# A change to a kernel

A Trainium2 kernel in raw Bass. Each change is traced through the code before it is run; then its result is given, and at the end why.

## The inputs

The reference program's inputs, by name, type and shape:

~~~text
x: float32 [4, 256, 256]
fside_BxS2xS2_0: float32 [4, 256, 256]
ctx_1024: float32 [4, 256, 128]
L0_attn_w_kv_a: float32 [256, 320]
L0_attn_q_a_gamma: float32 [192]
L0_attn_w_qb: float32 [192, 3072]
L0_attn_kv_a_gamma: float32 [64]
L0_attn_w_kvb: float32 [64, 4096]
L0_attn_w_o: float32 [2048, 256]
L0_ffn_router_w: float32 [32, 256]
L0_ffn_e_bias: float32 [32]
L0_ffn_W_gate: float32 [32, 256, 128]
L0_ffn_W_up: float32 [32, 256, 128]
L0_ffn_W_down: float32 [32, 128, 256]
L0_ffn_shared_gate: float32 [256, 256]
L0_ffn_shared_up: float32 [256, 256]
L0_ffn_shared_down: float32 [256, 256]
~~~

## The kernel

This version passes the check below. Parts that the changes do not touch are left out, as marked.

~~~python
from contextlib import ExitStack
import concourse.bass as bass
from concourse import mybir
ALU = mybir.AluOpType
ACT = mybir.ActivationFunctionType
AX = mybir.AxisListType
F32 = mybir.dt.float32
BF16 = mybir.dt.bfloat16
U32 = mybir.dt.uint32
P = 128
B, S, D = 4, 256, 256
NT = B * S // P
NJ = S // P
KD = D // P
NH, DN, DR, DV, QL, KL = 16, 128, 64, 128, 192, 64
DQK = KL + DR
# ... lines 17 to 22 stand in the diff
SLOTS = E * CAP
NS = SLOTS // P
XG = 4
NG_E = E // XG
XR = 64
NPAIR = E // 2
# ... lines 29 to 31 left out
MIXED = (5, 6, 7)
FINISH = ("combine", 0), ("mix", 5), ("combine", 1), ("mix", 6), ("combine", 2), ("combine", 3), ("mix", 7), (
    "combine", 4)
I = 128
WE = 2 * KD * I + D
NVEC = QL + KL + E
NFOLD = QL + 2 * KL + D
SM_SCALE = 1.0 / float(DN + DR) ** 0.5
# ... lines 40 to 52 stand in the diff
CROSS_AND_ROUTE = (
    ("x_stats", 0), ("x_norm", 2), ("x_T", 4), ("x_smooth", 2), ("x_scale", 1), ("x_back", 4),
    ("x_qscale", 1), ("x_round", 2), ("x_qT", 4), ("x_mm", 3), ("x_tanh", 1), ("x_gate", 1), ("x_smooth2", 2),
# ... lines 56 to 63 stand in the diff
FILL = (
    ("x_stats", ("r_groups", 2)), ("x_norm", ("r_best", 2)), ("x_T", ("r_choose", 2)),
# ... lines 66 to 74 left out
def plan():
# ... lines 76 to 83 stand in the diff
        places[at - 4].append(("ln1_stats", b))
        places[at - 2].append(("ln1_norm", b))
        for t in (2 * b, 2 * b + 1):
# ... lines 87 to 94 stand in the diff
        places[4 * NH * b + (WX_AT if b else WX_FIRST)].append(("wx", b))
        if b == B - 1:
            break
        at = 4 * NH * (b + 1) + Y_AT
# ... lines 99 to 105 left out
        for kind, gap in CROSS_AND_ROUTE:
            at += gap if b < B - 2 else min(gap, 3)
            if b == B - 2 and kind.startswith("scatter"):
                break
# ... lines 110 to 116 stand in the diff
            elif what == "scores":
                steps.append(("scores", hn))
            elif what == "norm" and hn >= 1:
                steps.append(("norm", hn - 1))
            elif what == "probsT" and hn >= 3:
# ... lines 122 to 131 stand in the diff
    steps += [("norm", NHU - 1), ("probsT", NHU - 3), ("y_first", 2 * b), ("probsT", NHU - 2),
              ("pv", NHU // 2 - 2), ("y_first", 2 * b + 1), ("probsT", NHU - 1)]
    steps += [step for step in left[:n] if step[0] != "r_logit"] + [("pv", NHU // 2 - 1), ("tail",)]
# ... lines 135 to 139 left out
    for kind, _ in CROSS_AND_ROUTE:
# ... lines 141 to 162 left out
    steps += [("gather", t) for t in range(NT) if t not in MIXED]
    steps += FINISH
    return steps
# ... lines 166 to 172 stand in the diff
    "s_gate": [("sg", 1)], "s_up": [("su", 1)], "s_down": [("sd", 1)],
# ... lines 174 to 176 left out
class Ring:
    def __init__(self, steps):
        self.at = {}
        filled, emptied, n = [0] * NBANK, [0] * NBANK, 0
        ring = list(range(NBANK))
        self.before_attention = None
        for step in steps:
            if step[0] == "attention":
# ... lines 185 to 201 stand in the diff
    y_dram = nc.dram_tensor("expert_out", (E * XR, D), F32, kind="Internal").ap()
    with ExitStack() as stack:
        def sb(name, shape, dt=F32):
            return stack.enter_context(nc.sbuf_tensor(name, shape, dt))
        def sem(name):
            return stack.enter_context(nc.semaphore(name))
        psum = stack.enter_context(nc.psum_tensor("psum", [P, NBANK, 512], F32))
        ps_pt = psum[:, BANK_PT, :]
        ps_o = psum[:, BANK_O, :]
        cst = sb("consts", [P, NCONST])
# ... lines 212 to 217 left out
        vec = sb("vectors", [P, NVEC])
        gam_q, gam_kv, bias_e = vec[:, 0:QL], vec[:, QL:QL + KL], vec[:, QL + KL:]
# ... lines 220 to 225 left out
        reg_b = sb("region_b", [P, 8192])
        reg_c = sb("region_c", [P, 4096])
        reg_g = sb("region_g", [P, 4096])
        reg_h = sb("region_h", [P, 4096])
# ... lines 230 to 242 stand in the diff
        def ybuf(g):
            o = (NS * D + g * 2 * D) % (NG_E * 2 * D)
            return reg_h[:, o:o + 2 * D]
# ... lines 246 to 254 left out
        def gate_up_of(e):
            return home(e)[:, 0:2 * KD * I].rearrange("p (k m) -> p k m", k=KD)
        def down_of(e):
# ... lines 258 to 264 stand in the diff
        act_s = reg_t[:, 1024:2048].rearrange("p (u k t) -> p u k t", u=2, k=2)
        th = reg_t[:, 2048:3072].rearrange("p (u q) -> p u q", u=4)
        hE = reg_r[:, 0:512].rearrange("p (u q) -> p u q", u=2)
        hET = reg_r[:, 512:1024].rearrange("p (u q) -> p u q", u=2)
        hn_f = reg_r[:, 0:512].rearrange("p (j d) -> p j d", j=NJ)
# ... lines 270 to 276 stand in the diff
        meta = reg_r[:, 1024 + NLATE:1024 + NLATE + 9 * NPAIR].rearrange("p (i m) -> p i m", i=NPAIR)
        wsel = reg_r[:, 1600:1600 + 5 * NPAIR].rearrange("p (m i) -> p m i", m=5)
        onehot = reg_b[:, 2048:8192].rearrange("p (i t) -> p i t", i=NPAIR)
        zeros = reg_g[:, 3584:4096]
        ssq = sb("sum_squares", [P, NT, 2])
# ... lines 282 to 289 stand in the diff
        stats = sb("bn_stats", [P, 2, 6])
        mv = sb("mean_var", [P, 3, NT, 2])
# ... lines 292 to 303 left out
        sc = sb("scores", [P, 3, NJ * E])
# ... lines 305 to 313 left out
        scat = sb("slot_scatter", [P, NT, TOPK], U32)
# ... lines 315 to 335 stand in the diff
        block = stack.enter_context(nc.Block())
        def c_(o, n):
            return cst[:, o:o + n]
        ident = c_(C_ID, P)
        masks = c_(C_MASK, 2 * P)
        def bank(item):
            return psum[:, ring.at[item][0], :]
        def wait_empty(eng, item):
            k, before, _, _ = ring.at[item]
            if before:
                eng.wait_ge(bank_emptied[k], before)
        def wait_filled(eng, item):
            k, _, filled, _ = ring.at[item]
            eng.wait_ge(bank_filled[k], filled)
        def wait_emptied(eng, item):
            k, _, _, after = ring.at[item]
            eng.wait_ge(bank_emptied[k], after)
        def fills(ins, item):
            ins.then_inc(bank_filled[ring.at[item][0]], 1)
        def empties(ins, item):
            ins.then_inc(bank_emptied[ring.at[item][0]], 1)
        step_no = {}
        for step in steps:
            kind = "ln" if step[0] in ("ln1_stats", "x_stats", "r_stats") else step[0]
            step_no[step] = sum(1 for k in step_no.values() if k[0] == kind), kind
# ... lines 361 to 386 stand in the diff
            sp.dma_start(cxT[:], ctx_t).then_inc(ld["cx"], 16)
            sp.dma_start(rwT[:], router_t).then_inc(ld["rw"], 16)
            sp.dma_start(shT[:], shared_t).then_inc(ld["sh"], 16)
            sp.wait_ge(sg["zeros_ready"], 1)
            xz = xp_dram.rearrange("(p a) d -> p (a d)", p=P)
# ... lines 392 to 409 stand in the diff
            sp.dma_start(late, consts[:, NCONST:NCONST + NLATE]).then_inc(ld["late"], 16)
            for b in range(B):
                sp.wait_ge(scattered[b], 16 * NJ * TOPK)
# ... lines 413 to 417 left out
            for side in range(2):
                sp.dma_start(meta[side * XR:side * XR + CAP], slots[side, :, :, W_TOK:]).then_inc(ld["meta"], 16)
            yv = y_dram.rearrange("(i p) d -> p i d", p=P)
            def store_outputs(i):
                wait_emptied(sp, ("dn", i))
                sp.dma_start(yv[:, 2 * i:2 * i + 2, :], ybuf(i).rearrange("p (i d) -> p i d", i=2)
                             ).then_inc(y_stored[i], 16)
            for e in range(NHOME, E):
                if (e - NHOME) % XG == 0:
                    wait_filled(sp, ("dn", (e - NHOME) // XG))
# ... lines 428 to 433 left out
            for i, (_, t) in enumerate(FINISH):
                sp.wait_ge(sg["combined"], i + 1)
                sp.dma_start(ov[:, t, :], xres[:, t, :]).then_inc(sg["out_stored"], 16)
            sp.wait_ge(sg["out_stored"], 16 * NT)
        @block.tensor
        def _(pe):
            def mm(out_, lhsT, rhs, first=True, last=True):
                return nc.tensor.matmul(out_, lhsT, rhs, start=first, stop=last)
# ... lines 442 to 445 left out
            def turn(out_, in_, idn=None):
                return nc.tensor.transpose(out_, in_, ident if idn is None else idn)
            def bf(item):
                return bank(item).bitcast(BF16)
            for step in steps:
                kind, a = step[0], step[1:]
                if kind == "setup":
                    pe.wait_ge(ld["consts"], 16)
                elif kind == "hT":
                    t, = a
                    pe.wait_ge(sg["h_ready"], nth("ln1_stats", t // NJ) + 1)
# ... lines 457 to 460 left out
                elif kind == "fused":
                    t, = a
                    if t == 0:
                        pe.wait_ge(ld["wkva"], 16)
# ... lines 465 to 470 left out
                elif kind == "latT":
                    t, = a
# ... lines 473 to 480 stand in the diff
                    wait_empty(pe, step)
                    for i in range(2):
                        w = folded(2 * p + i)
                        wkT = w[:, QL:QL + KL]
                        mm_halves(bank(step)[:, i * KL:(i + 1) * KL], w[:, 0:P], wkT)
                        mm(bank(step)[0:64, 128 + i * KL:128 + (i + 1) * KL], w[:, P:QL], wkT)
                    for i in range(2):
# ... lines 488 to 514 stand in the diff
                    b, n = hn // NH, hn % NH
# ... lines 516 to 530 stand in the diff
                    if hn >= 1:
# ... lines 532 to 535 left out
                elif kind == "pv":
# ... lines 537 to 539 left out
                    if pr % 2 == 0 and pr:
# ... lines 541 to 550 stand in the diff
                    pe.wait_ge(sg["exp_done"], NHU)
                    pe.wait_ge(sg["probsT_copied"], NHU)
                    pe.wait_ge(sg["heads_copied"], NHU // GH)
# ... lines 554 to 566 left out
                elif kind == "x_T":
                    b, = a
                    item = ("xT", b)
                    pe.wait_ge(sg["h_ready"], nth("x_stats", b) + 1)
# ... lines 571 to 576 left out
                elif kind == "x_back":
                    b, = a
                    for item, src in ((("xs", b), xsT), (("ws", b), wsT)):
                        if item[0] == "xs":
                            wait_emptied(pe, ("xT", b))
                        else:
                            pe.wait_ge(sg["scaledT_w"], b + 1)
# ... lines 584 to 589 left out
                elif kind == "x_qT":
                    b, = a
                    item = ("xqT", b)
                    if b == 0:
                        pe.wait_ge(sg["consts_ready"], 1)
                    pe.wait_ge(sg["q_ready"], b + 1)
# ... lines 596 to 736 left out
                elif kind == "mix":
                    t, = a
                    pe.wait_ge(sg["onehot_ready"], NPAIR)
                    wait_emptied(pe, ("dn", NG_E - 1))
                    wait_empty(pe, step)
                    c0 = MIXED.index(t) * P
# ... lines 743 to 753 left out
                elif kind == "down":
# ... lines 755 to 758 left out
                    for pair in range(XG // 2):
                        for side in range(2):
                            e = g * XG + 2 * pair + side
                            c0 = pair * P + side * XR
# ... lines 763 to 766 left out
        def _(act):
            def copy(out_, in_, scale=1.0):
                return nc.scalar.activation(out_, in_, ACT.Copy, scale=scale)
            for step in steps:
                kind, a = step[0], step[1:]
                if kind == "hT":
                    t, = a
                    wait_filled(act, step)
                    if t >= 2:
                        wait_filled(act, ("fused", t - 2))
                    empties(copy(hT_f[:, t % 2, :], bank(step)[:, 0:256]), step)
                elif kind == "fused":
                    t, = a
                    wait_filled(act, step)
                    if t >= 1:
                        act.wait_ge(sg["squares_ready"], t)
                        act.wait_ge(sg["lat_ready"], t)
# ... lines 784 to 789 left out
                elif kind == "latT":
                    t, = a
# ... lines 792 to 817 stand in the diff
                    pr = probs[:, hn % 4, :]
# ... lines 819 to 822 left out
                elif kind == "probsT" and a[0] % 2 != PT_DVE:
# ... lines 824 to 827 left out
                    copy(probsT[:, hn % 4, :], ps_pt[:, 0:384]).then_inc(sg["probsT_copied"], 1)
# ... lines 829 to 839 left out
                elif kind == "x_scale":
                    b, = a
                    act.wait_ge(sg["smooth_ready"], b + 1)
# ... lines 843 to 848 left out
                elif kind == "x_qscale":
                    b, = a
                    act.wait_ge(sg["inv_ready"], b + 1)
# ... lines 852 to 868 left out
                elif kind == "x_tanh":
                    b, = a
                    wait_emptied(act, ("h1", b))
                    nc.scalar.activation(gu[:, 2, :], gu[:, 0, :], ACT.Tanh, scale=0.5).then_inc(sg["gate_tanh"], 1)
# ... lines 873 to 939 left out
        def _(dve):
# ... lines 941 to 959 left out
            for step in steps:
                kind, a = step[0], step[1:]
                if kind == "setup":
                    v.memset(zeros, 0.0).then_inc(sg["zeros_ready"], 1)
                    link(v.memset(ones_bf[:], 1.0))
                elif kind == "ln1_stats":
                    b, = a
                    dve.wait_ge(ld[f"x{b}"], 16)
                    ln_stats(0, b)
                elif kind == "ln1_norm":
# ... lines 970 to 974 left out
                    if b == 0:
                        dve.wait_ge(ld["consts"], 16)
                        v.tensor_copy(id_bf[:], ident)
                        v.tensor_copy(tri_bf[:], c_(C_TRI, P)).then_inc(sg["consts_ready"], 1)
                elif kind == "latents":
                    t, = a
                    if t == 0:
                        dve.wait_ge(ld["vec"], 16)
                    dve.wait_ge(sg["rms_ready"], t + 1)
# ... lines 984 to 992 stand in the diff
                    kp = fused_s[:, QL + KL:QL + KL + DR]
                    o = (t % NJ) * DR
                    v.tensor_tensor(kr[:, 0, :], kp, c_(C_COS + o, DR), ALU.mult)
# ... lines 996 to 1026 stand in the diff
                    link(v.reciprocal(rsum[:, hn, :], sums[:, hn, :]))
                    pr = probs[:, hn % 4, :]
# ... lines 1029 to 1031 left out
                elif kind == "scores":
                    hn, = a
                    dve.wait_ge(sg["scores_ready"], hn + 1)
# ... lines 1035 to 1042 left out
                elif kind == "probsT":
                    hn, = a
                    if hn % 2 == PT_DVE:
# ... lines 1046 to 1048 left out
                        v.tensor_copy(probsT[:, hn % 4, :], ps_pt[:, 0:384]).then_inc(sg["probsT_copied"], 1)
                elif kind == "y_add":
# ... lines 1051 to 1054 left out
                    if t == NT - 1:
                        v.memset(xpT[:, :, SLOTS:], 0.0).then_inc(sg["padding_ready"], 1)
                elif kind == "wx":
                    b, = a
                    if b == 0:
                        dve.wait_ge(ld["fs"], 16)
                        dve.wait_ge(ld["cx"], 16)
# ... lines 1062 to 1112 left out
                    v.tensor_scalar(qb[:], qa, ROUND, ROUND, ALU.add, ALU.subtract).then_inc(sg["q_ready"], 1)
# ... lines 1114 to 1287 left out
                    empties(v.scalar_tensor_tensor(es[:, 1, :], es[:, 0, :], 1.0, bank(("sg", b)),
                                                   ALU.add, ALU.mult), ("sg", b))
# ... lines 1290 to 1320 left out
                elif kind == "slot_weights":
                    dve.wait_ge(ld["late"], 16)
                    dve.wait_ge(ld["meta"], 32)
# ... lines 1324 to 1330 left out
                elif kind == "onehot":
                    i, = a
                    if i == 0:
                        wait_filled(dve, ("dn", (SLOTS_A + SLOTS_B - 1) // XG))
                    v.tensor_scalar(onehot[:, i, :], late[:, NPAIR:], meta[:, i, 0:1], wsel[:, TOPK, i:i + 1],
                                    ALU.is_equal, ALU.mult).then_inc(sg["onehot_ready"], 1)
# ... lines 1337 to 1342 left out
                elif kind == "combine":
# ... lines 1344 to 1347 left out
                    for k in range(TOPK):
                        n = (t % 2) * TOPK + k
                        dve.wait_ge(gathered[n], 16 * (t // 2 + 1))
                        ins = v.scalar_tensor_tensor(xres[:, t, :], gbuf[:, n, :], wtok[:, t, k:k + 1],
# ... lines 1352 to 1356 left out
        def _(pool):
# ... lines 1358 to 1363 left out
            for step in steps:
                kind, a = step[0], step[1:]
                if kind == "setup":
# ... lines 1367 to 1375 stand in the diff
                    tt = slice(NJ * b, NJ * (b + 1))
                    pool.wait_ge(sg["ln_stats"], nth(*step) + 1)
# ... lines 1378 to 1380 left out
                elif kind == "fused":
                    t, = a
                    pool.wait_ge(sg["squares_ready"], t + 1)
                    link(g.tensor_scalar(weps[:, t, :], ssq[:, t, :], EPS_RMS, None, ALU.add))
# ... lines 1385 to 1395 stand in the diff
                    g.tensor_tensor(sm[:, b, 4:6], sm[:, b, 2:4], pos_half[:].broadcast_to([P, 2]), ALU.pow
                                    ).then_inc(sg["smooth_root"], 1)
# ... lines 1398 to 1419 left out
                elif kind == "gather":
                    t, = a
                    if t == 0:
                        pool.wait_ge(sg["gather_ready"], B)
# ... lines 1424 to 1427 left out
                    for k in range(TOPK):
                        n = (t % 2) * TOPK + k
                        g.indirect_dma_start(
                            out=gbuf[:, n, :], out_offset=None, in_=y_dram,
                            in_offset=bass.IndirectOffsetOnAxis(ap=gath[:, t, k:k + 1], axis=0),
# ... lines 1433 to 1439 stand in the diff
    c[:, C_TRI:C_TRI + P] = i[:, None] < i[None, :]
    freq = (1.0 / np.float32(10000.0) ** (np.arange(0, DR, 2, dtype=np.float32) / np.float32(DR))).astype(np.float32)
    for j in range(NJ):
        angle = (np.arange(P, dtype=np.float32) + np.float32(j * P))[:, None] * freq[None, :]
        cos, sin = np.cos(angle).astype(np.float32), np.sin(angle).astype(np.float32)
# ... lines 1445 to 1456 stand in the diff
    f = {n: np.asarray(a) for n, a in inputs.items()}
    wqb = f["L0_attn_w_qb"].reshape(QL, NH, DN + DR)
    wkvb = f["L0_attn_w_kvb"].reshape(KL, NH, 2 * DN)
    wo = f["L0_attn_w_o"].reshape(NH, P, D)
    fold = np.concatenate([wqb[:, :, 0:DN].transpose(2, 1, 0), wkvb[:, :, 0:DN].transpose(2, 1, 0),
                           wkvb[:, :, DN:].transpose(2, 1, 0), wo.transpose(1, 0, 2)], 2)
    tiled = lambda a, k: a.reshape((k, P) + a.shape[1:]).swapaxes(0, 1)
    gate, up, down = (f["L0_ffn_W_" + n] for n in ("gate", "up", "down"))
# ... lines 1465 to 1483 stand in the diff
    import numpy as _np
# ... lines 1485 to 1490 left out
    for name, a in given.items():
        arrays[f"in_{name}_dram"] = a
        args.append(nc.dram_tensor(f"in_{name}_dram", a.shape, _mybir.dt.from_np(a.dtype), kind="ExternalInput").ap())
    args.append(nc.dram_tensor("out_0_dram", (B, S, D), F32, kind="ExternalOutput").ap())
# ... lines 1495 to 1497 left out
~~~

## The check

Each version is built for the chip and then run in the instruction-level simulator with its race detector on. The run must end, and the outputs must be finite and agree with the reference within bounds. A version can fail by a data race, a semaphore race, a deadlock, NaN or inf, wrong values, a read of memory that it has not written, or a refusal by the build. The simulator fills memory that was never written with NaN and refuses most reads of bytes that still belong to an earlier tile.

## Change 1, to the kernel above

~~~diff
--- before.py
+++ after.py
@@ -17,6 +17,7 @@
 HC = 4
 GH = 4
 NHU = B * NH
+NCH = NHU // HC
 E, TOPK, NG, TKG = 32, 4, 8, 3
 EG = E // NG
 CAP = 40
@@ -40,13 +41,15 @@
 EPS_LN, EPS_RMS, EPS_Q, QMAX = 1e-5, 1e-6, 1e-6, 127.0
 ROUND = 12582912.0
 NOSLOT = 4096.0
-BANK_S, BANK_PT, BANK_O, BANK_Q, BANK_W = 0, 2, 3, 4, 5
+BANK_S, BANK_PT, BANK_O, BANK_R, BANK_W = 0, 2, 3, 4, 5
 NBANK = 8
 PT_DVE = 0
 C_ID, C_MASK, C_TRI, C_COS, C_SIN, C_I32, C_I8, C_SLOT0 = 0, 128, 384, 512, 640, 768, 800, 808
 C_TOKEN = 840
 NCONST = C_TOKEN + NT
+NROPE = 3 * S
 C_EXPERT, C_MIXED = NCONST, NCONST + NPAIR
+C_ROPE = C_MIXED + 128 * len(MIXED)
 NLATE = NPAIR + len(MIXED) * P
 SLOTS_A, SLOTS_B, SLOTS_C = 9, 10, 5
 NHOME = SLOTS_A + SLOTS_B + SLOTS_C
@@ -56,8 +59,8 @@
     ("x_scale2", 1), ("x_back2", 4), ("x_qscale2", 1), ("x_round2", 2), ("x_qT2", 4), ("x_mm2", 3),
     ("r_stats", 1), ("r_norm", 2), ("r_T", 4), ("r_logit", 3), ("r_groups", 1), ("r_best", 0),
     ("r_choose", 1), ("r_weights", 2), ("r_pos", 4), ("r_slots", 1)) + tuple((f"scatter{i}", 4) for i in range(NJ * TOPK))
-EVEN_SLOT = ("scores", 0, "norm", 1, "q", "probsT", 2, "qT", 3)
-ODD_SLOT = ("norm", "scores", "rope", 0, "probsT", 1, "pv", 2, 3)
+EVEN_SLOT = ("scores", 0, "norm", 1, "q_rope", "probsT", "rope", 2, 3)
+ODD_SLOT = ("norm", "scores", 0, "probsT", 1, "pv", 2, "q_latent", 3)
 Y_AT, WX_AT, WX_FIRST = 19, 55, 11
 PREP_AT = (4, 0), (5, 3), (6, 10), (7, 13)
 FRONT_AT, FRONT_GAPS, FRONT_NEXT = (6, 36, 50), (0, 2, 5, 8), 4
@@ -76,8 +79,7 @@
     places = [[] for _ in range(4 * NHU + 200)]
     steps = [("setup",), ("ln1_stats", 0), ("ln1_norm", 0), ("hT", 0), ("hT", 1), ("fused", 0), ("fused", 1),
              ("latents", 0), ("latents", 1), ("prepM", 0), ("latT", 0), ("prepM", 1), ("latT", 1),
-             ("q", 0, 0), ("rope", 0, 0), ("q", 1, 0), ("rope", 1, 0), ("prepM", 2), ("prepM", 3),
-             ("qT", 0, 0), ("qT", 1, 0), ("q", 0, 1), ("rope", 0, 1)]
+             ("q_rope", 0), ("rope", 0), ("q_latent", 0), ("prepM", 2), ("prepM", 3)]
     for p, at in PREP_AT:
         places[at].append(("prepM", p))
     for b, at in zip((1, 2, 3), FRONT_AT):
@@ -87,8 +89,6 @@
             for kind, gap in zip(("hT", "fused", "latents", "latT"), FRONT_GAPS):
                 places[at + gap].append((kind, t))
             at += FRONT_NEXT
-    units = [(NJ * b + j, c) for b in range(B) for c in range(NH // HC) for j in range(NJ)]
-    ahead = 3
     def late(kind, b):
         return ("scatter", b, int(kind[7:])) if kind.startswith("scatter") else (kind, b)
     for b in range(B):
@@ -110,7 +110,7 @@
             places[at].append(late(kind, b))
     steps += [("attention",)]
     for hn in range(NHU):
-        u = hn // 2 + ahead
+        u = hn // HC + 1
         for what in ODD_SLOT if hn % 2 else EVEN_SLOT:
             if what in (0, 1, 2, 3):
                 steps += places[4 * hn + what]
@@ -122,10 +122,8 @@
                 steps.append(("probsT", hn - 3))
             elif what == "pv" and hn >= 5:
                 steps.append(("pv", (hn - 5) // 2))
-            elif what in ("q", "rope") and u < len(units):
-                steps.append((what,) + units[u])
-            elif what == "qT" and u <= len(units):
-                steps.append(("qT",) + units[u - 1])
+            elif what in ("q_rope", "rope", "q_latent") and hn % HC < 2 and u < NCH:
+                steps.append((what, u))
     b = B - 1
     left = [step for place in places[4 * NHU:] for step in place]
     n = left.index(("r_groups", b - 1)) if ("r_groups", b - 1) in left else 0
@@ -166,7 +164,7 @@
 ITEMS = {
     "hT": [("hT", 1)], "fused": [("fused", 1)], "latT": [("latT", 1)],
     "prepM": [("prepM", 1)],
-    "q": [("q", 1)], "qT": [("qT", 1)], "y_first": [("y", 1)],
+    "q_rope": [("q_rope", 1)], "q_latent": [("q_latent", 1)], "y_first": [("y", 1)],
     "x_T": [("xT", 1)], "x_back": [("xs", 1), ("ws", 1)], "x_qT": [("xqT", 1), ("xb", 1)],
     "x_mm": [("h1", 1)], "x_back2": [("as", 1)], "x_qT2": [("aqT", 1), ("wb", 1)], "x_mm2": [("h2", 1)],
     "r_T": [("h3T", 1)], "r_logit": [("logit", 1)], "r_pos": [("pos", 1)],
@@ -185,17 +183,17 @@
                 self.before_attention = list(emptied)
                 ring = list(range(BANK_W, NBANK))
             elif step[0] == "tail":
-                ring = list(range(NBANK))
+                ring, n = list(range(NBANK)), 0
             for name, empties in ITEMS.get(step[0], []):
-                if name == "q" and self.before_attention:
-                    k = BANK_Q
+                if name == "q_rope" and self.before_attention:
+                    k = BANK_R
                 else:
                     k = ring[n % len(ring)]
                     n += 1
                 self.at[(name,) + step[1:]] = (k, emptied[k], filled[k] + 1, emptied[k] + empties)
                 filled[k] += 1
                 emptied[k] += empties
-def decoder_layer(nc, x, w_kv_a, vectors, fold, rope0, rope1, fside_t, ctx_t, router_t, shared_t, experts, consts, out):
+def decoder_layer(nc, x, w_kv_a, vectors, fold, rope0, rope1, rope_t, fside_t, ctx_t, router_t, shared_t, experts, consts, out):
     steps = plan()
     ring = Ring(steps)
     xp_dram = nc.dram_tensor("expert_rows", (SLOTS, XW), F32, kind="Internal").ap()
@@ -230,13 +228,18 @@
         def folded(h):
             c, o = h // HC, (h % HC) * NFOLD
             return reg_b[:, o:o + NFOLD] if c == NH // HC - 1 else reg_a[:, c * HC * NFOLD + o:c * HC * NFOLD + o + NFOLD]
-        qT = reg_b[:, 4096:6144].rearrange("p (c h t) -> p c h t", c=2, h=HC)
+        tables = reg_b[:, 2304:3072]
+        cos_t = tables[:, 0:S].rearrange("p (o t) -> p o t", o=1).broadcast_to([P, 2, S])
+        sin_t = tables[:, S:].rearrange("p (o t) -> p o t", o=2)
+        qT = reg_b[:, 3072:5120].rearrange("p (c h t) -> p c h t", c=2, h=HC)
+        kT2 = reg_b[:, 5120:6144].rearrange("p (b m) -> p b m", b=B)
+        rp = reg_b[:, 6144:7168].rearrange("p (u o t) -> p u o t", u=2, o=2)
+        rx = reg_b[:, 7168:8192].rearrange("p (u o t) -> p u o t", u=2, o=2)
         wf0 = reg_c[:, 0:2048].rearrange("p (c m) -> p c m", c=NH // HC)
-        wf1 = reg_c[:, 2048:4096].rearrange("p (c m) -> p c m", c=NH // HC)
+        wf1 = reg_c[:, 2048:3072].rearrange("p (c m) -> p c m", c=NH // HC)
         oT = reg_g[:, :].rearrange("p (b i t) -> p b i t", b=2, i=NH // 2)
         xpT = reg_g[:, 0:KD * (SLOTS + XR - CAP)].rearrange("p (k s) -> p k s", k=KD)
-        kv = reg_h[:, 0:1024].rearrange("p (t m) -> p t m", t=NT)
-        kT = reg_h[:, 1024:2048].rearrange("p (b m) -> p b m", b=B)
+        kT = reg_h[:, 0:1024].rearrange("p (b m) -> p b m", b=B)
         qn0 = reg_h[:, 2048:3072].rearrange("p (t m) -> p t m", t=NT)
         qn1 = reg_h[:, 3072:4096].rearrange("p (t m) -> p t m", t=NT)
         rows = reg_h[:, 0:NS * D].rearrange("p (i d) -> p i d", i=NS)
@@ -258,7 +261,6 @@
             return home(e)[:, 2 * KD * I:WE]
         reg_t = sb("region_t", [P, 3072])
         reg_r = sb("region_r", [P, 2048])
-        wkva = reg_b[:, 6144:6784].rearrange("p (k n) -> p k n", k=KD)
         probs = reg_t[:, 0:1536].rearrange("p (u q) -> p u q", u=4)
         probsT = reg_t[:, 1536:3072].rearrange("p (u q) -> p u q", u=4)
         es = reg_t[:, 0:1024].rearrange("p (u q) -> p u q", u=2)
@@ -270,7 +272,7 @@
         hT_f = reg_r[:, 512:1024].rearrange("p (i m) -> p i m", i=2)
         fused_s = reg_r[:, 1024:1344]
         sq = reg_r[:, 1408:1664]
-        qn = reg_r[:, 1664:1664 + 2 * QL].rearrange("p (i m) -> p i m", i=2)
+        qn = reg_c[:, 3072:3072 + 2 * (QL + KL)].rearrange("p (i m) -> p i m", i=2)
         qa = reg_r[:, 0:1024].rearrange("p (i d) -> p i d", i=4)
         gu = reg_r[:, 1024:2048].rearrange("p (i d) -> p i d", i=4)
         late = reg_r[:, 1024:1024 + NLATE]
@@ -282,8 +284,8 @@
         rrms = sb("rrms", [P, NT, 2])
         weps = sb("rms_eps", [P, NT, 2])
         kr = sb("k_rope_tmp", [P, 2, DR])
-        qs = sb("q_chunk", [P, 2, HC * DQK])
-        qr = sb("q_rope_tmp", [P, 2, HC * DR])
+        wkva = sb("w_kv_a", [P, KD, QL + KL + DR])
+        kv = sb("kv", [P, NT, DR + KL + DR])
         nmax = sb("neg_max", [P, NHU, 2])
         sums = sb("prob_sums", [P, NHU, NJ])
         rsum = sb("prob_rsums", [P, NHU, NJ])
@@ -315,21 +317,22 @@
         gath = sb("slot_gather", [P, NT, TOPK], U32)
         wtok = sb("token_weights", [P, NT, TOPK])
         gbuf = reg_b[:, 0:2048].rearrange("p (n d) -> p n d", n=8)
-        ld = {k: sem("ld_" + k) for k in ("consts", "x0", "x1", "x2", "x3", "wkva", "vec", "fs", "cx", "rw", "sh", "late", "meta")}
+        ld = {k: sem("ld_" + k) for k in ("consts", "x0", "x1", "x2", "x3", "wkva", "vec", "fs", "cx", "rw", "sh", "late", "meta", "tables")}
         ld_fold = [sem(f"ld_fold{c}") for c in range(NH // HC)]
         ld_rope_cols = sem("ld_rope_cols")
         ld_experts = [sem(f"ld_experts{g}") for g in range(E // XG)]
         ld_rows = [sem(f"ld_rows{i}") for i in range(NS // 2)]
         bank_filled = [sem(f"bank_filled{k}") for k in range(NBANK)]
         bank_emptied = [sem(f"bank_emptied{k}") for k in range(NBANK)]
-        names = """consts_ready halves_ready zeros_ready tail_rows_zero padding_ready meta_zeroed onehot_ready
+        names = """consts_ready halves_ready zeros_ready padding_ready meta_zeroed onehot_ready
             ln_stats ln_rstd h_ready squares_ready rms_ready lat_ready
             scores_ready max_ready exp_done probs_normed probsT_done probsT_copied heads_done heads_copied
-            rope_parts rope_added ratio_ready smooth_root smooth_ready scaledT_w inv_ready q_ready gate_tanh
+            rope_added ratio_ready smooth_root smooth_ready scaledT_w inv_ready q_ready gate_tanh
             ratio2_ready smooth_root2 smooth_ready2 scaledT_a scaledT_c inv2_ready q2_ready
             chosen_ready weights_ready slots_ready gather_ready shared_tanh xp_zeroed expert_tanh combined out_stored
             dve_chain pool_chain""".split()
         sg = {n: sem(n) for n in names}
+        rope_moved = [[sem(f"rope_moved{i}_{h}") for h in range(HC)] for i in range(2)]
         scattered = [sem(f"scattered{b}") for b in range(B)]
         y_stored = [sem(f"y_stored{g}") for g in range(NG_E)]
         gathered = [sem(f"gathered{i}") for i in range(8)]
@@ -361,26 +364,37 @@
             step_no[step] = (kind, step_no[step][0])
         def nth(*step):
             return step_no[step][1]
-        q_order = [step for step in steps if step[0] == "qT"]
         @block.sync
         def _(sp):
             def load_expert(e):
                 sp.dma_start(home(e), experts[:, e]).then_inc(ld_experts[e // XG], 16)
+            def move_rope(u):
+                sp.wait_ge(sg["rope_added"], u + 1)
+                if u >= 2:
+                    sp.wait_ge(sg["scores_ready"], HC * (u - 1))
+                for h in range(HC):
+                    for half in range(2):
+                        o = (KL if h % 2 == 0 else 0) + half * DR // 2
+                        sp.dma_start(qT[o:o + DR // 2, u % 2, h, :], rp[h * DR // 2:(h + 1) * DR // 2, u % 2, half, :]
+                                     ).then_inc(rope_moved[u % 2][h], 16)
             def load_fold(c):
                 n = HC * NFOLD
                 dst = reg_b[:, 0:n] if c == NH // HC - 1 else reg_a[:, c * n:(c + 1) * n]
                 sp.dma_start(dst, fold[:, c]).then_inc(ld_fold[c], 16)
             sp.dma_start(xres[:, 0:2, :], x[:, 0:2]).then_inc(ld["x0"], 16)
             sp.dma_start(cst[:], consts[:, 0:NCONST]).then_inc(ld["consts"], 16)
-            sp.dma_start(wkva, w_kv_a).then_inc(ld["wkva"], 16)
+            sp.dma_start(wkva[:], w_kv_a).then_inc(ld["wkva"], 16)
             sp.dma_start(vec[:], vectors).then_inc(ld["vec"], 16)
             load_fold(0)
             sp.dma_start(wf0[:, :, HC * KL:], rope0).then_inc(ld_rope_cols, 16)
-            sp.dma_start(wf1[0:KL, :, HC * KL:], rope1).then_inc(ld_rope_cols, 16)
+            for side in range(2):
+                sp.dma_start(wf1[side * KL:(side + 1) * KL, :, 2 * KL:], rope1[side]).then_inc(ld_rope_cols, 16)
+            sp.dma_start(tables, rope_t).then_inc(ld["tables"], 16)
             load_fold(1)
             sp.dma_start(xres[:, 2:4, :], x[:, 2:4]).then_inc(ld["x1"], 16)
             load_fold(2)
             load_fold(3)
+            move_rope(0)
             sp.dma_start(xres[:, 4:6, :], x[:, 4:6]).then_inc(ld["x2"], 16)
             sp.dma_start(xres[:, 6:8, :], x[:, 6:8]).then_inc(ld["x3"], 16)
             sp.dma_start(fsT[:], fside_t).then_inc(ld["fs"], 16)
@@ -392,18 +406,21 @@
             n = SLOTS * XW // P // NZ
             for i in range(NZ):
                 sp.dma_start(xz[:, n * i:n * (i + 1)], zeros[:, 0:n]).then_inc(sg["xp_zeroed"], 16)
+            move_rope(1)
             for p in range(NH // 2):
                 wait_emptied(sp, ("prepM", p))
-            for e in range(SLOTS_A + 5):
+            early = list(range(SLOTS_A + 3))
+            for u in range(2, NCH):
+                move_rope(u)
+                if early:
+                    load_expert(early.pop(0))
+            for e in early:
                 load_expert(e)
-            wait_filled(sp, ("fused", NT - 1))
-            for e in range(SLOTS_A + 8, SLOTS_A + SLOTS_B):
-                load_expert(e)
-            wait_filled(sp, q_order[-1])
+            wait_filled(sp, ("q_latent", NCH - 1))
             for e in range(SLOTS_A + SLOTS_B, NHOME):
                 load_expert(e)
             sp.wait_ge(sg["scores_ready"], NHU)
-            for e in range(SLOTS_A + 5, SLOTS_A + 8):
+            for e in range(SLOTS_A + 3, SLOTS_A + SLOTS_B):
                 load_expert(e)
             wait_emptied(sp, ("h2", B - 1))
             sp.wait_ge(sg["meta_zeroed"], 1)
@@ -473,8 +490,9 @@
                     pe.wait_ge(sg["lat_ready"], t + 1)
                     wait_empty(pe, step)
                     turn(bank(step)[:, 0:P], qn[:, t % 2, 0:P])
-                    turn(bank(step)[:, P:2 * P], kv[:, t, :])
-                    fills(turn(bank(step)[0:64, 2 * P:3 * P], qn[:, t % 2, P:QL]), step)
+                    turn(bank(step)[:, P:2 * P], kv[:, t, DR:])
+                    turn(bank(step)[:, 3 * P:4 * P], kv[:, t, 0:KL + DR])
+                    fills(turn(bank(step)[:, 2 * P:3 * P], qn[:, t % 2, P:QL + KL]), step)
                 elif kind == "prepM":
                     p, = a
                     pe.wait_ge(ld_fold[2 * p // HC], 16)
@@ -488,27 +506,32 @@
                         w = folded(2 * p + i)
                         last = mm(bank(step)[i * KL:(i + 1) * KL, 256:512], w[:, QL + KL:QL + 2 * KL], w[:, QL + 2 * KL:])
                     fills(last, step)
-                elif kind == "q":
-                    t, c = a
-                    if t < NJ:
+                elif kind == "q_rope":
+                    u, = a
+                    b, c = u // (NH // HC), u % (NH // HC)
+                    if b == 0:
                         for p in range(HC * c // 2, HC * (c + 1) // 2):
                             wait_emptied(pe, ("prepM", p))
-                        pe.wait_ge(ld_rope_cols, 32)
-                    if nth(*step) == 0:
-                        pe.wait_ge(sg["tail_rows_zero"], 2)
-                    wait_emptied(pe, ("latT", t))
+                        pe.wait_ge(ld_rope_cols, 48)
+                    for j in range(NJ):
+                        wait_emptied(pe, ("latT", NJ * b + j))
+                    lat = ("q_latent", u)
                     wait_empty(pe, step)
-                    mm(bank(step), qn0[:, t, :], wf0[:, c, :], True, False)
-                    fills(mm(bank(step), qn1[:, t, :], wf1[:, c, :], False, True), step)
-                elif kind == "qT":
-                    u = nth(*step)
-                    pe.wait_ge(sg["rope_added"], u + 1)
-                    wait_empty(pe, step)
-                    for i in range(HC):
-                        last = turn(bank(step)[:, i * P:(i + 1) * P], qs[:, u % 2, i * P:(i + 1) * P])
-                    fills(last, step)
+                    wait_empty(pe, lat)
+                    q0 = qn0[:, NJ * b:NJ * (b + 1), :].rearrange("p j t -> p (j t)")
+                    q1 = qn1[:, NJ * b:NJ * (b + 1), :].rearrange("p j t -> p (j t)")
+                    for i, o in enumerate((bank(step), bank(lat))):
+                        for side in range(2):
+                            m0 = (1 - i) * HC * KL + side * P
+                            mm(o[:, side * S:(side + 1) * S], wf0[:, c, m0:m0 + P], q0, side == 0, False)
+                    for i, item in enumerate((step, lat)):
+                        m0 = (1 - i) * P
+                        for side in range(2):
+                            last = mm(bank(item)[:, side * S:(side + 1) * S], wf1[side * KL:(side + 1) * KL, c, m0:m0 + P],
+                                      q1[side * KL:(side + 1) * KL], False, side == 1)
+                        fills(last, item)
                 elif kind == "attention":
-                    for k in range(BANK_Q):
+                    for k in range(BANK_R):
                         pe.wait_ge(bank_emptied[k], ring.before_attention[k])
                 elif kind == "scores":
                     hn, = a
@@ -516,15 +539,17 @@
                     if n == 0:
                         for j in range(NJ):
                             wait_emptied(pe, ("latT", NJ * b + j))
-                    if n % HC == 0:
-                        for j in range(NJ):
-                            wait_emptied(pe, ("qT", NJ * b + j, n // HC))
+                    u = hn // HC
+                    if n % HC < 2:
+                        wait_emptied(pe, ("q_latent", u))
+                    pe.wait_ge(rope_moved[u % 2][n % HC], 32 * (u // 2 + 1))
                     if hn >= 2:
                         pe.wait_ge(sg["max_ready"], hn - 1)
                     o = psum[:, BANK_S + hn % 2, :]
                     q = qT[:, (hn // HC) % 2, n % HC, :]
-                    mm(o[:, 0:P], q[:, 0:P], kT[:, b, 0:P])
-                    mm(o[:, P:3 * P], q[:, P:2 * P], kT[:, b, :]).then_inc(sg["scores_ready"], 1)
+                    k = kT if n % 2 == 0 else kT2
+                    mm(o[:, 0:P], q[:, 0:P], k[:, b, 0:P])
+                    mm(o[:, P:3 * P], q[:, P:2 * P], k[:, b, :]).then_inc(sg["scores_ready"], 1)
                 elif kind == "probsT":
                     hn, = a
                     pe.wait_ge(sg["probs_normed"], hn + 1)
@@ -541,10 +566,10 @@
                         pe.wait_ge(sg["heads_copied"], pr // 2)
                     c0 = (pr % 2) * S
                     for i in range(2):
-                        mm(ps_o[i * KL:(i + 1) * KL, c0:c0 + S], kv[:, 2 * b, 0:KL],
+                        mm(ps_o[i * KL:(i + 1) * KL, c0:c0 + S], kv[:, 2 * b, DR:DR + KL],
                            probsT[:, (2 * pr + i) % 4, 0:2 * P], True, False)
                     for i in range(2):
-                        last = mm(ps_o[i * KL:(i + 1) * KL, c0 + P:c0 + S], kv[:, 2 * b + 1, 0:KL],
+                        last = mm(ps_o[i * KL:(i + 1) * KL, c0 + P:c0 + S], kv[:, 2 * b + 1, DR:DR + KL],
                                   probsT[:, (2 * pr + i) % 4, 2 * P:3 * P], False, True)
                     last.then_inc(sg["heads_done"], 1)
                 elif kind == "tail":
@@ -792,26 +817,17 @@
                     wait_filled(act, step)
                     copy(qn0[:, t, :], bank(step)[:, 0:P])
                     copy(kT[:, t // 2, (t % 2) * P:(t % 2 + 1) * P], bank(step)[:, P:2 * P])
-                    empties(copy(qn1[0:KL, t, :], bank(step)[0:64, 2 * P:3 * P]), step)
-                elif kind == "q":
-                    t, c = a
-                    u = nth(*step)
+                    copy(kT2[:, t // 2, (t % 2) * P:(t % 2 + 1) * P], bank(step)[:, 3 * P:4 * P])
+                    empties(copy(qn1[:, t, :], bank(step)[:, 2 * P:3 * P]), step)
+                elif kind == "q_latent":
+                    u, = a
                     wait_filled(act, step)
                     if u >= 2:
-                        wait_filled(act, q_order[u - 2])
-                    if u >= 2:
-                        act.wait_ge(sg["rope_added"], u - 1)
-                    empties(copy(qs[:, u % 2].rearrange("p (h two x) -> p two h x", h=HC, two=2),
-                                 bank(step).rearrange("p (two h x) -> p two h x", two=2, h=HC), SM_SCALE), step)
-                elif kind == "qT":
-                    t, c = a
-                    b = t // NJ
-                    wait_filled(act, step)
-                    C = (NH // HC) * b + c
-                    if C >= 2:
-                        act.wait_ge(sg["scores_ready"], HC * (C - 1))
-                    empties(copy(qT[:, C % 2, :, (t % 2) * P:(t % 2 + 1) * P],
-                                 bank(step).rearrange("p (h m) -> p h m", h=HC)), step)
+                        act.wait_ge(sg["scores_ready"], HC * (u - 1))
+                    for side in range(2):
+                        r = slice(side * KL, (side + 1) * KL)
+                        last = copy(qT[r, u % 2, side::2, :], bank(step)[r].rearrange("p (h t) -> p h t", h=2), SM_SCALE)
+                    empties(last, step)
                 elif kind == "scores":
                     hn, = a
                     act.wait_ge(sg["max_ready"], hn + 1)
@@ -984,9 +1000,11 @@
                     wait_emptied(dve, ("fused", t))
                     if t >= 2:
                         wait_filled(dve, ("latT", t - 2))
-                    v.scalar_tensor_tensor(qn[:, t % 2, :], fused_s[:, 0:QL], rrms[:, t, 0:1], gam_q,
+                    v.scalar_tensor_tensor(qn[:, t % 2, 0:QL], fused_s[:, 0:QL], rrms[:, t, 0:1], gam_q,
                                            ALU.mult, ALU.mult)
-                    v.scalar_tensor_tensor(kv[:, t, 0:KL], fused_s[:, QL:QL + KL], rrms[:, t, 1:2], gam_kv,
+                    v.scalar_tensor_tensor(qn[:, t % 2, QL:], fused_s[:, P:QL], rrms[:, t, 0:1], gam_q[:, P:QL],
+                                           ALU.mult, ALU.mult)
+                    v.scalar_tensor_tensor(kv[:, t, DR:DR + KL], fused_s[:, QL:QL + KL], rrms[:, t, 1:2], gam_kv,
                                            ALU.mult, ALU.mult)
                     if t >= 1:
                         dve.wait_ge(sg["lat_ready"], t)
@@ -996,31 +1014,29 @@
                     link(v.tensor_tensor(kr[:, 1, :].rearrange("p (two x) -> p two x", two=2)[:, ::-1, :],
                                          kp.rearrange("p (two x) -> p two x", two=2),
                                          c_(C_SIN + o, DR).rearrange("p (two x) -> p two x", two=2), ALU.mult))
-                    v.tensor_tensor(kv[:, t, KL:], kr[:, 0, :], kr[:, 1, :], ALU.add).then_inc(sg["lat_ready"], 1)
+                    v.tensor_tensor(kv[:, t, 0:DR], kr[:, 0, :], kr[:, 1, :], ALU.add)
+                    v.tensor_tensor(kv[:, t, DR + KL:], kr[:, 0, :], kr[:, 1, :], ALU.add).then_inc(sg["lat_ready"], 1)
                 elif kind == "prepM":
                     p, = a
                     wait_filled(dve, step)
                     pb = bank(step)
                     o = (p % 2) * 2 * KL
                     v.tensor_copy(wf0[:, p // 2, o:o + 2 * KL], pb[:, 0:128])
-                    v.tensor_copy(wf1[0:KL, p // 2, o:o + 2 * KL], pb[0:64, 128:256])
+                    r = slice((p % 2) * KL, (p % 2 + 1) * KL)
+                    v.tensor_copy(wf1[r, p // 2, 0:2 * KL], pb[0:64, 128:256])
                     empties(v.tensor_copy(w_mo[:, p, :], pb[:, 256:512]), step)
                 elif kind == "rope":
-                    t, c = a
-                    u = nth(*step)
-                    wait_emptied(dve, ("q",) + a)
+                    u, = a
+                    item = ("q_rope", u)
+                    if u == 0:
+                        dve.wait_ge(ld["tables"], 16)
+                    wait_filled(dve, item)
                     if u >= 2:
-                        dve.wait_ge(sg["rope_added"], u - 1)
-                    o = (t % NJ) * DR
-                    qp = qs[:, u % 2].rearrange("p (h m) -> p h m", h=HC)[:, :, KL:]
-                    v.tensor_tensor(
-                        qr[:, u % 2].rearrange("p (h two x) -> p h two x", h=HC, two=2)[:, :, ::-1, :],
-                        qp.rearrange("p h (two x) -> p h two x", two=2),
-                        c_(C_SIN + o, DR).rearrange("p (o two x) -> p o two x", o=1, two=2
-                                                    ).broadcast_to([P, HC, 2, DR // 2]), ALU.mult)
-                    v.tensor_tensor(qp, qp,
-                                    c_(C_COS + o, DR).rearrange("p (o x) -> p o x", o=1).broadcast_to([P, HC, DR]),
-                                    ALU.mult).then_inc(sg["rope_parts"], 1)
+                        for h in range(HC):
+                            dve.wait_ge(rope_moved[u % 2][h], 32 * (u // 2))
+                    q = bank(item).rearrange("p (o t) -> p o t", o=2)
+                    v.tensor_tensor(rx[:, u % 2, ::-1, :], q, sin_t, ALU.mult)
+                    empties(v.tensor_tensor(rp[:, u % 2], q, cos_t, ALU.mult), item)
                 elif kind == "norm":
                     hn, = a
                     dve.wait_ge(sg["exp_done"], hn + 1)
@@ -1367,9 +1383,6 @@
                     g.memset(neg_half[:], -0.5).then_inc(sg["halves_ready"], 1)
                     g.memset(pos_half[:], 0.5).then_inc(sg["halves_ready"], 1)
                     pool.wait_ge(sg["halves_ready"], 2)
-                    g.memset(reg_c[KL:P, 2048:4096], 0.0).then_inc(sg["tail_rows_zero"], 1)
-                    g.memset(reg_h[KL:P, 3072:4096], 0.0).then_inc(sg["tail_rows_zero"], 1)
-                    pool.wait_ge(sg["tail_rows_zero"], 2)
                 elif kind in ("ln1_stats", "x_stats", "r_stats"):
                     b, = a
                     tag = ("ln1_stats", "x_stats", "r_stats").index(kind)
@@ -1385,11 +1398,9 @@
                     g.tensor_tensor(rrms[:, t, :], weps[:, t, :], neg_half[:].broadcast_to([P, 2]), ALU.pow
                                     ).then_inc(sg["rms_ready"], 1)
                 elif kind == "rope":
-                    u = nth(*step)
-                    pool.wait_ge(sg["rope_parts"], u + 1)
-                    qp = qs[:, u % 2].rearrange("p (h m) -> p h m", h=HC)[:, :, KL:]
-                    g.tensor_tensor(qp, qp, qr[:, u % 2].rearrange("p (h x) -> p h x", h=HC), ALU.add
-                                    ).then_inc(sg["rope_added"], 1)
+                    u, = a
+                    wait_emptied(pool, ("q_rope", u))
+                    g.tensor_tensor(rp[:, u % 2], rp[:, u % 2], rx[:, u % 2], ALU.add).then_inc(sg["rope_added"], 1)
                 elif kind == "x_T":
                     b, = a
                     pool.wait_ge(sg["ratio_ready"], b + 1)
@@ -1433,7 +1444,7 @@
                             bounds_check=E * XR - 1, oob_is_err=False).then_inc(gathered[n], 16)
 def shape_constants():
     import numpy as np
-    c = np.zeros((P, NCONST + NLATE), np.float32)
+    c = np.zeros((P, NCONST + NLATE + NROPE), np.float32)
     i = np.arange(P)
     c[:, C_ID:C_ID + P] = np.eye(P)
     c[:, C_MASK + P:C_MASK + 2 * P] = np.where(i[None, :] > i[:, None], -1e30, 0.0)
@@ -1445,12 +1456,15 @@
         o = j * DR
         c[:, C_COS + o:C_COS + o + DR] = np.concatenate([cos, cos], 1)
         c[:, C_SIN + o:C_SIN + o + DR] = np.concatenate([sin, -sin], 1)
+    angle = (np.arange(S, dtype=np.float32)[None, :] * freq[:, None]).astype(np.float32)
+    cos, sin = (np.tile(f(angle).astype(np.float32) * np.float32(SM_SCALE), (HC, 1)) for f in (np.cos, np.sin))
+    c[:, C_ROPE:] = np.concatenate([cos, sin, -sin], 1)
     c[:, C_I32:C_I32 + E] = np.arange(E)
     c[:, C_I8:C_I8 + NG] = np.arange(NG)
     c[:, C_SLOT0:C_SLOT0 + E] = np.arange(E) * CAP
     c[:, C_TOKEN:C_TOKEN + NT] = np.arange(NT)[None, :] * P + i[:, None]
     c[:, C_EXPERT:C_EXPERT + NPAIR] = 2 * np.arange(NPAIR)[None, :] + i[:, None] // XR
-    c[:, C_MIXED:] = np.concatenate([np.arange(t * P, (t + 1) * P) for t in MIXED])
+    c[:, C_MIXED:C_ROPE] = np.concatenate([np.arange(t * P, (t + 1) * P) for t in MIXED])
     return c
 def laid_out(inputs):
     import numpy as np
@@ -1465,19 +1479,22 @@
     gate_up = np.concatenate([gate, up], 2).reshape(E, KD, P, 2 * I).transpose(2, 0, 1, 3).reshape(P, E, 2 * KD * I)
     shared = [tiled(f["L0_ffn_shared_" + n].T, KD) for n in ("gate", "up", "down")]
     vectors = np.concatenate([f["L0_attn_q_a_gamma"], f["L0_attn_kv_a_gamma"], f["L0_ffn_e_bias"]])
+    rope = wqb[:, :, DN:].reshape(QL, NH // HC, HC, 2, DR // 2).swapaxes(2, 3).reshape(QL, NH // HC, HC * DR)
+    c = shape_constants()
     given = {
         "x": tiled(f["x"].reshape(B * S, D), NT),
         "w_kv_a": tiled(f["L0_attn_w_kv_a"], KD),
         "vectors": np.broadcast_to(vectors[None], (P, NVEC)),
         "fold": fold.reshape(P, NH // HC, HC * NFOLD),
-        "rope0": wqb[0:P, :, DN:].reshape(P, NH // HC, HC * DR),
-        "rope1": wqb[P:, :, DN:].reshape(KL, NH // HC, HC * DR),
+        "rope0": rope[0:P],
+        "rope1": rope[P:].reshape(KL, NH // HC, 2, P).transpose(2, 0, 1, 3),
+        "rope_t": c[:, C_ROPE:],
         "fside_t": f["fside_BxS2xS2_0"].reshape(B, D, KD, P).transpose(3, 0, 2, 1).reshape(P, B, 2 * D),
         "ctx_t": f["ctx_1024"].transpose(2, 0, 1),
         "router_t": tiled(f["L0_ffn_router_w"].T, KD),
         "shared_t": np.stack(shared, 1),
         "experts": np.concatenate([gate_up, down.transpose(1, 0, 2)], 2),
-        "consts": shape_constants(),
+        "consts": c[:, 0:C_ROPE],
     }
     return {n: np.ascontiguousarray(a) for n, a in given.items()}
 def kernel(**inputs):
~~~

### Trace

1. The diff, hunk by hunk.
 - Constants: NCH = 16 chunks, BANK_R = 4, NROPE and C_ROPE added.
 - Slot tables: "q_rope" and "rope" go into EVEN_SLOT, "q_latent" into ODD_SLOT. The start-up steps are rewritten.
 - plan(): `u = hn // HC + 1`, and the three q steps are issued where `hn % HC < 2`.
 - ITEMS and Ring: q_rope takes bank 4 during attention, q_latent takes the ring, and n is reset at the tail.
 - Buffers: tables, qT, kT2, rp and rx are in region_b. wf1 is 1024 columns, qn sits in region_c 3072:3584, wkva and kv are their own tensors, qs and qr are gone.
 - Semaphores: ld["tables"] and rope_moved[2][4] are added; rope_parts and tail_rows_zero go.
 - SP: move_rope and new expert order. PE: latT has four turns, q_rope fills two banks, scores use kT or kT2.
 - ACT: latT copies and the q_latent copy. DVE: latents, prepM, rope. Pool: the memsets go and the rope add changes. Host layout follows.

2. region_b layout. tables is 2304:3072 (768 = 3*256), qT 3072:5120, kT2 5120:6144, rp 6144:7168, rx 7168:8192. The fold chunk 3 takes HC*NFOLD = 4*(192+128+256) = 4*576 = 2304 columns, so it ends where tables starts. region_c: wf0 0:2048, wf1 2048:3072 (4 chunks of 256), qn 3072:3584. kT in region_h is 0:1024, below qn0 at 2048. The views are disjoint.

3. Space. wkva adds 2*320*4 = 2560 bytes, kv 8*192*4 = 6144; qs removes 4096 and qr 2048. The growth is 2560 bytes per partition plus nothing else visible; the total cannot be formed from the printed lines.

4. Are all rows of wf1 and qn1 written, now that the zeroing memsets are gone? prepM writes `wf1[r, p // 2, 0:2 * KL]` with r = 0:64 for even p and 64:128 for odd p. rope1 fills columns 128:256 on both halves, and PE waits `ld_rope_cols, 48` (three DMAs). qn is 256 wide with the last 64 duplicated, so the turn of columns 128:256 gives 128 rows and `copy(qn1[:, t, :], ...)` writes them all. This closes.

5. Matmul arithmetic. bank(step) takes `m0 = HC*KL = 256` of wf0, the rope columns; bank(lat) takes 0. The tail adds K = 64 from rows 0:64 into columns 0:256 and rows 64:128 into 256:512. Heads (0,1) and (2,3) land on the two sides of the latent bank; the ACT copy `qT[r, u % 2, side::2, :]` takes rows 0:64 for heads 0,2 and 64:128 for heads 1,3. Even heads have latent low and rope high; kT from `kv[:, t, DR:]` has latent then rope. Odd heads are reversed, as is kT2. Consistent.

6. Those tail matmuls use different row tiles on one bank, back to back, with nothing between. The Trainium skill's PSUM page says different row tiles may not access one bank at the same time and that software must synchronise them. On the chip this is a hazard for side 0 then side 1. Whether the race detector counts two writes of one engine queue to disjoint columns is not shown. It stays open as a possible B.

7. Rope. The bank holds x halves as o = 0,1. `rx[:, u % 2, ::-1, :]` = q * (sin, -sin), giving rx[1] = x0*sin and rx[0] = -x1*sin; adding rp gives the usual rotation. Pool waits on q_rope emptied; that increment sits on the second DVE op. DVE issues the rx write just before it. The VectorE page says the next op does not start until the pipe empties, but that this is no data-visibility fence for the same engine. In-order completion of DVE writes makes the later op's increment cover the earlier write. For u >= 2 DVE waits rope_moved at 32*(u//2), equal to the two DMAs of each earlier use of that half. At u = 2 that is 32, which `move_rope(0)` posts. This closes.

8. SP order. move_rope(0) waits rope_added 1, needing tables, vec, folds and x0, all issued before it. move_rope(1) needs chunk 1 at hn = 0, before the expert loads. For u >= 2 it waits scores_ready 4*(u-1), which comes before the scores that read chunk u. No cycle appears there.

9. Ring. PE fills q_latent inside the q_rope step: `wait_empty(pe, step)` and `wait_empty(pe, lat)`. But Ring assigns q_latent's bank and its `before` count at the later q_latent step. Question: can the items lying between the two steps wrap the three-bank ring 5,6,7? q_rope for hn = 4m comes after place 4hn+1, and q_latent in the odd slot comes after place 4(hn+1)+2. So places 4hn+2 to 4hn+6 lie between. Three ring items there would give q_latent the bank of the first of them.

10. Front places: start 6, 36, 50, gaps 0, 2, 5, 8, next 4.
 - hn = 0, places 2..6: prepM 5 at 3, hT 2 at 6. Two items, so q_latent 1 gets the third bank.
 - hn = 4, places 18..22: latT 3 at 18 (10+8). One item.
 - hn = 8, places 34..38: hT 4 at 36, fused 4 at 38. Two items.
 - hn = 12, places 50..54: hT 6 at 50, fused 6 at 52, hT 7 at 54. Three items, each of count 1 in ITEMS.
 Place 54 is `what == 2` of hn = 13, and ODD_SLOT has "q_latent" after 2, so hT 7 precedes q_latent.

11. At hn = 12, u = 12//4+1 = 4 < 16, so both ("q_rope", 4) and ("q_latent", 4) exist. Ring gives hT 6 bank k, fused 6 and hT 7 the other two, and q_latent 4 bank k again. Its `before` is emptied[k] including hT 6's increment. q_rope itself takes bank 4 through `self.before_attention`, so it does not advance n.

12. Can that count be met otherwise? PE at q_rope 4 waits bank_emptied[k] >= a value whose last increment is `empties(copy(hT_f...), step)` of hT 6. ACT issues that after `wait_filled(act, step)`, and the fill is a PE instruction after q_rope 4 in PE's own program. Later users of bank k need PE too. Earlier users supply exactly one fewer. PE therefore waits for its own later work.

13. Could another printed placement break the count of three? Cross and y places start at 4*NH*1+19 = 83, wx is at 11 and 55, prepM ends at 13. Any extra item in 50..54 would still leave a ring item after q_rope sharing the bank. The unprinted ring lines cannot undo this, since the Ring loop body is wholly in the diff.

14. Weighing: the circular wait at q_rope 4 holds on every schedule. The row-tile pair in step 6 runs earlier but is only possible as a detected conflict. The forecast is that PE stops for ever at q_rope 4, followed by ACT, DVE, Pool and SP.

Verdict before the run: it deadlocks (chance of passing: 4 in 100).

### Result

The version failed with a data race.

~~~text
PsumBankConflict: PSUM bank conflict (core 0): PE WRITE(psum) and the earlier PE WRITE(psum) both use PSUM bank 0, partitions 0-31, and nothing orders them: the earlier instruction is PE instruction #37 and engine PE is only synchronized with PE instructions through #32. PSUM collision: two Tensor Engine matmuls from different row tiles (stationary operands at SBUF partitions 0 and 64, tiling mode 64x128) write the same PSUM bank quadrant (partitions 0-127 and 0-127) without ordering. The PE array runs different row tiles of one tiling mode concurrently; on trn2 this is NRT error 1004 (PSUM_COLLISION) at 4 or more fp32 columns per matmul and silently wrong sums at 1-2 columns.
Prior Instruction I-386 :  PE Matmult out=[dt.float32@psum_set:[[4096, 128], [1, 256]]] in=[dt.float32@region_h_set+3072:[[4096, 64], [1, 256]], dt.float32@region_c_set+2176:[[4096, 64], [1, 128]]] start_tensor_calc=False stop_tensor_calc=False tile_size=(64, 128) tile_position=(0, 0) 
Current Instruction I-387 :  PE Matmult out=[dt.float32@psum_set+256:[[4096, 128], [1, 256]]] in=[dt.float32@region_h_set+265216:[[4096, 64], [1, 256]], dt.float32@region_c_set+264320:[[4096, 64], [1, 128]]] start_tensor_calc=False stop_tensor_calc=True tile_size=(64, 128) tile_position=(64, 0)  update:S[bank_filled0]++1
~~~

## Trying a fix

Step 6 found it: I-386 and I-387 are q_rope 0's two tails on bank 0, row tiles 0 and 64. A repair must give each bank one row tile, without a wait. Steps 9 to 12 hold too: q_latent must follow q_rope with no ring item between.

~~~diff
--- before.py
+++ after.py
@@ -60,6 +60,6 @@
     ("r_stats", 1), ("r_norm", 2), ("r_T", 4), ("r_logit", 3), ("r_groups", 1), ("r_best", 0),
     ("r_choose", 1), ("r_weights", 2), ("r_pos", 4), ("r_slots", 1)) + tuple((f"scatter{i}", 4) for i in range(NJ * TOPK))
-EVEN_SLOT = ("scores", 0, "norm", 1, "q_rope", "probsT", "rope", 2, 3)
-ODD_SLOT = ("norm", "scores", 0, "probsT", 1, "pv", 2, "q_latent", 3)
+EVEN_SLOT = ("scores", 0, "norm", 1, "probsT", 2, "q_rope", "q_latent", "rope", 3)
+ODD_SLOT = ("norm", "scores", 0, "probsT", 1, "pv", 2, 3)
 Y_AT, WX_AT, WX_FIRST = 19, 55, 11
 PREP_AT = (4, 0), (5, 3), (6, 10), (7, 13)
@@ -388,6 +388,5 @@
             load_fold(0)
             sp.dma_start(wf0[:, :, HC * KL:], rope0).then_inc(ld_rope_cols, 16)
-            for side in range(2):
-                sp.dma_start(wf1[side * KL:(side + 1) * KL, :, 2 * KL:], rope1[side]).then_inc(ld_rope_cols, 16)
+            sp.dma_start(wf1[KL:P, :, :], rope1).then_inc(ld_rope_cols, 16)
             sp.dma_start(tables, rope_t).then_inc(ld["tables"], 16)
             load_fold(1)
@@ -513,5 +512,5 @@
                         for p in range(HC * c // 2, HC * (c + 1) // 2):
                             wait_emptied(pe, ("prepM", p))
-                        pe.wait_ge(ld_rope_cols, 48)
+                        pe.wait_ge(ld_rope_cols, 32)
                     for j in range(NJ):
                         wait_emptied(pe, ("latT", NJ * b + j))
@@ -526,8 +525,8 @@
                             mm(o[:, side * S:(side + 1) * S], wf0[:, c, m0:m0 + P], q0, side == 0, False)
                     for i, item in enumerate((step, lat)):
-                        m0 = (1 - i) * P
+                        r = slice((1 - i) * KL, (2 - i) * KL)
                         for side in range(2):
-                            last = mm(bank(item)[:, side * S:(side + 1) * S], wf1[side * KL:(side + 1) * KL, c, m0:m0 + P],
-                                      q1[side * KL:(side + 1) * KL], False, side == 1)
+                            last = mm(bank(item)[:, side * S:(side + 1) * S], wf1[r, c, side * P:(side + 1) * P],
+                                      q1[r], False, side == 1)
                         fills(last, item)
                 elif kind == "attention":
@@ -1023,6 +1022,5 @@
                     o = (p % 2) * 2 * KL
                     v.tensor_copy(wf0[:, p // 2, o:o + 2 * KL], pb[:, 0:128])
-                    r = slice((p % 2) * KL, (p % 2 + 1) * KL)
-                    v.tensor_copy(wf1[r, p // 2, 0:2 * KL], pb[0:64, 128:256])
+                    v.tensor_copy(wf1[0:KL, p // 2, o:o + 2 * KL], pb[0:64, 128:256])
                     empties(v.tensor_copy(w_mo[:, p, :], pb[:, 256:512]), step)
                 elif kind == "rope":
@@ -1488,5 +1486,5 @@
         "fold": fold.reshape(P, NH // HC, HC * NFOLD),
         "rope0": rope[0:P],
-        "rope1": rope[P:].reshape(KL, NH // HC, 2, P).transpose(2, 0, 1, 3),
+        "rope1": rope[P:],
         "rope_t": c[:, C_ROPE:],
         "fside_t": f["fside_BxS2xS2_0"].reshape(B, D, KD, P).transpose(3, 0, 2, 1).reshape(P, B, 2 * D),
~~~

Rows 0:64 of wf1 now hold all latent tails and rows 64:128 all rope tails, so each bank sees one row tile; qn1 carries the same values in both halves. The size stays 1024 columns, and two DMAs give the count 32. With q_rope and q_latent adjacent, no ring item can steal the bank, which closes the circular wait at q_rope 4. The left-out placements, and later races that this early stop hid, remain the risk. Chance of passing: 77 in 100.

The patched version passed the check.

The run confirms the whole patch, which was not run on a chip. It cures the fault and adds no wait, and it keeps both q products and `kT2`. The slot move was not tested alone. "with no ring item between" is too strict: two may stand there, and only a third gives `q_latent` the bank of the first. "must give each bank one row tile" is too: a wait between the tiles, or 128-row products, would also do.

## Why change 1 failed

The rule goes by bank and quadrant: two TensorE writes from different row tiles of one tiling mode need an order of their own, and neither queue order nor disjoint columns supplies it. Before the change `q` multiplied all 128 rows of `wf1[:, c, :]`, padded with zeros, so there were no row tiles. A chip would be harmed too: the Trainium skill's PSUM page gives error 1004 at 4 or more fp32 columns.

The trace in hindsight. Step 6 found the very pair but left it open, asking whether "two writes of one engine queue to disjoint columns" count. The message answers this for the check, and the PSUM page, which the step cites, for the chip. The result counts the PSUM bank conflict as a data race.

Step 14 then ranked it as "only possible", although the pair is certain at `("q_rope", 0)`, before attention begins. The predicted stop comes later, at `("q_rope", 4)`.

Recounted, steps 9 to 12 hold, and so does the conclusion of step 13. Its "wx is at 11 and 55" is false: for `b = 1` the place is `4 * NH * b + WX_AT` = 64 + 55 = 119. Neither 11 nor 119 lies in 50..54. The deadlock is a likely second fault that no run showed. The patched version does not have it: `q_latent` directly follows `q_rope` in `EVEN_SLOT`, so no ring item lies between the fill and the assignment of its bank.

Step 7 closed on "In-order completion of DVE writes". The VectorE page gives a start-to-start gap and denies a visibility fence, so that page does not supply the reason. The patched version keeps both DVE instructions and the Pool wait, so the run does not show the step's conclusion to be wrong.

To carry over. When matmuls use only part of the array's rows and their operands start at different SBUF partitions, as the K=64 products at 0 and 64 do here, check that no PSUM bank and quadrant receives writes from two row tiles of one tiling mode without ordering. PE queue order and disjoint columns do not separate them.
